# A change to a kernel

A Trainium2 kernel in raw Bass. Each change is traced through the code before it is run; then its result is given, and at the end why.

## The inputs

The reference program's inputs, by name, type and shape:

~~~text
x: float32 [8, 112, 256]
ctx_1024: float32 [8, 375, 256]
g_xattn: float32 [2]
g_ffn: float32 [2]
L0_xattn_Wq: float32 [256, 256]
L0_xattn_Wkv: float32 [256, 512]
L0_xattn_Wp: float32 [256, 256]
L0_xattn_bp: float32 [256]
L0_xattn_ln_g: float32 [16]
L0_xattn_ln_b: float32 [16]
L0_ffn_weight: float32 [256, 256]
L0_ffn_aux_weight1: float32 [256, 256]
L0_ffn_aux_weight2: float32 [256, 256]
L0_ffn_bias: float32 [256]
L1_xattn_Wq1: float32 [256, 512]
L1_xattn_Wk1: float32 [256, 512]
L1_xattn_Wv1: float32 [256, 512]
L1_xattn_Wk2: float32 [256, 512]
L1_xattn_Wv2: float32 [256, 512]
L1_xattn_Wo: float32 [512, 256]
L1_xattn_bo: float32 [256]
L1_ffn_gate_w: float32 [8, 256]
L1_ffn_gate_up_proj: float32 [8, 2048, 256]
L1_ffn_down_proj: float32 [8, 256, 1024]
~~~

## The kernel

This version passes the check below. Parts that the changes do not touch are left out, as marked.

~~~python
import itertools
import numpy as np
import concourse.bass as bass
from concourse import mybir
from contextlib import ExitStack
F = mybir.dt.float32
FR = mybir.dt.float32r
I32 = mybir.dt.int32
U32 = mybir.dt.uint32
ALU = mybir.AluOpType
ACT = mybir.ActivationFunctionType
AX = mybir.AxisListType
NB, NQ, NC, D = 8, 112, 375, 256
H0, H1 = 16, 8
NT = NB * NQ
# ... lines 16 to 21 stand in the diff
        self.entries, self.ordinal, self.total = [], {}, {}
    def put(self, stage, *i):
        self.total[stage] = self.total.get(stage, 0) + 1
        self.ordinal[(stage, *i)] = self.total[stage]
        self.entries.append((stage, *i))
    def n(self, stage, *i):
        return self.ordinal[(stage, *i)]
class Engine:
    def __init__(self, eng):
        self.eng, self.met = eng, [{}]
    def wait_ge(self, sem, value):
        if self.met[-1].get(sem.name, 0) < value:
            self.eng.wait_ge(sem, value)
            self.met[-1][sem.name] = value
# ... lines 36 to 40 left out
def f_(ap):
    return ap.bitcast(F)
# ... lines 43 to 49 left out
    if stage in ("wo", "f2"):
        return "res", i[0] % NB, 2 if stage == "f2" else 1 if i[0] < NB else 3
    if stage in ("kp", "v"):
# ... lines 53 to 91 left out
def attention_order():
# ... lines 93 to 95 left out
    def at(time, *entry):
# ... lines 97 to 105 left out
    for k, stage in enumerate(("ff0", "ff0c", "ff1", "ff1c", "ff2", "ff2c")):
        at((9.5, 11.7, 16.5, 19.7, 21.5, 24.7)[k], stage)
    for q in range(NQUAD):
        for d, stage in QUAD:
            at(TQ * q + d, stage, q)
    pair_at = [T1 + TP * p if p < NPAIR - 4 else T1 + TP * (NPAIR - 4) + TL * (p - NPAIR + 4) for p in range(NPAIR)]
    for b in range(NB):
        for d, stage, *i in PREP1 if b else FIRST1:
            at(pair_at[4 * max(b - 1, 0)] + d, stage, b, *i)
    for p, (n, f) in enumerate(PAIRED):
        last = n == 2 * NB - 1
        for d, stage in PAIR_LAST if last else PAIR:
            at(pair_at[p] + d, stage, n, f)
        if f == H1 // 2 - 1:
            for d, stage, *i in TAIL_LAST if last else TAIL1:
                at(pair_at[p] + d, stage, n if stage in ("aT", "wo") else n - NB, *i)
    at(T1 + 5, "rconst")
    for d, c in SPLIT:
        at(pair_at[NPAIR - 4] + d, "split", 0, c)
    for _, _, entry in sorted(timed):
        order.put(*entry)
    return order
def expert_order():
    order = Order()
    put = order.put
    for x in range(2):
        for c in range(3):
            put("load", x, c)
    put("pair", 0)
    put("ahead", 0)
    put("pair", 1)
    for c in range(3):
        put("load", 2, c)
    put("xin", 0)
    units = [(x, dc) for x in range(NE) for dc in range(4)]
    for i in range(len(units) + 2):
# ... lines 142 to 147 stand in the diff
                    put("pair", x + 2)
        if 1 <= i <= len(units):
            put("hid", *units[i - 1])
        if i >= 2:
            p, pdc = units[i - 2]
            put("down", p, pdc)
            if pdc == 3:
                put("sent", p)
                put("over", p)
                put("oversent", p)
                if p + 1 < NE:
                    put("ahead", p + 1)
                if p + 3 < NE:
# ... lines 161 to 168 stand in the diff
    ctx = ExitStack()
    with ctx:
        def sb(name, shape, dt=F):
            return ctx.enter_context(nc.sbuf_tensor(name, shape, dt))
        sems = {}
        def s(name):
            if name not in sems:
                sems[name] = ctx.enter_context(nc.semaphore("s_" + name))
            return sems[name]
        def overlay(size, *groups):
            made = {}
            for group in groups:
                with ExitStack() as own:
                    for name, n, dt in group:
                        made[name] = own.enter_context(nc.sbuf_tensor(name, [128, n], dt))
            sb(groups[0][0][0] + "_all", [128, size])
            return made
        ps = ctx.enter_context(nc.psum_tensor("ps", [128, 8, 512], F))
        ident = sb("ident", [128, 128])
        X = sb("X", [NQ, NB, D])
        XN = sb("XN", [NQ, NB, ROW])
        st = sb("st", [NQ, NB, 6])
        mv = sb("mv", [NQ, NB, 2])
        ve = sb("ve", [NQ, NB])
        rstd = sb("rstd", [NQ, NB])
        mhalf = sb("mhalf", [128, 48])
        gt = sb("gt", [128, 4])
        tg = sb("tg", [128, 4])
        w1n = ("Wq1", "Wk1", "Wv1", "Wk2", "Wv2")
        B = overlay(30720,
                    [("CT", 6000, F)] + [(n, 1024, F) for n in w1n] +
                    [("KT0", 1504, F), ("QA0", 448, F), ("QB0", 448, F), ("V00", 1536, F), ("ZT", 1032, F),
                     ("_0", 2776, F), ("KN0", 2048, F), ("KN1", 2048, F), ("kraw", 1024, F), ("KT1", 1504, F),
                     ("QA1", 448, F), ("QB1", 448, F), ("V01", 1536, F), ("GB", 512, F), ("_5", 1264, F), ("WO", 1024, F)],
# ... lines 203 to 214 left out
        CT, ZT = tile("CT", 128, 2, 3000), tile("ZT", 128, 4 * ROW)
# ... lines 216 to 227 left out
        WS, XGf = overlay(3584, [("WS", 3584, F)], [("XGf", 2048, FR)]).values()
        XTf, XTo = overlay(1792, [("XT", 1792, F)], [("XTo", 1536, FR)]).values()
# ... lines 230 to 234 left out
        GW = sb("GW", [128, 2, NE])
        bias = sb("bias", [NQ, 3, D])
        PF = sb("P", [128, 5120])
        P = PF[0:NQ, 0:2048].rearrange("p (a b) -> p a b", a=4)
        PT = PF[:, 2048:4736].rearrange("p (a b) -> p a b", a=6)
        PQ = PF[0:125, 1088:5120].rearrange("p (a b) -> p a b", a=3)
        nm = sb("nm", [NQ, 4])
        rsum = sb("rsum", [NQ, 4])
        rinv = sb("rinv", [NQ, 4])
        sq = sb("sq", [125, 2, 512])
        ss = sb("ss", [125, 2, 32])
        sv = sb("sv", [125, 2, 32])
        sr = sb("sr", [125, 2, 32])
        rd = sb("rd", [NQ, 16])
        ob, aw, aT = S2[:, 512:960], S2[0:NQ, 1024:1536], S2[:, 1536:1984]
        FT, FC = (S2[:, o:o + 512].rearrange("p (a b) -> p a b", a=2) for o in (2048, 2560))
        tt = sb("tt", [NQ, 2, D])
        G, Bt = (B["GB"][0:NQ, i * 256:(i + 1) * 256] for i in range(2))
        R = {n: sb("r_" + n, [NQ, NB, NE]) for n in ("p", "e1", "o1", "e2", "o2", "p2", "m", "t", "u")}
        r1 = {n: sb("q_" + n, [NQ, NB]) for n in ("mx", "z", "v1", "v2", "a", "b", "s1", "s2", "d")}
        i1, i2 = sb("i1", [NQ, NB], U32), sb("i2", [NQ, NB], U32)
        cnt = sb("cnt", [NQ, NE + 1], I32)
        dec = sb("dec", [NQ, NE])
        ebase = sb("ebase", [NQ, NE])
        base_ = sb("base", [NQ, 2, NE])
        ebi = sb("ebi", [NQ, 2, NE], I32)
# ... lines 261 to 271 stand in the diff
            return bass.IndirectOffsetOnAxis(ap=rows_i[:, x, t_:t_ + 1], axis=0)
        def scatter(e, rows, src):
            return e.indirect_dma_start(ys, rows, src, None)
# ... lines 275 to 281 left out
        YSo = PTf[:, 3072:3328]
# ... lines 283 to 314 left out
        def scores_of(n):
            return pair(n, H1 // 2)
        def first_layer_left(w, b):
# ... lines 318 to 324 stand in the diff
            return tile_.rearrange("p (h d) -> p h d", d=32)
        def tensor_attention(e, w):
            def take(*entry):
# ... lines 328 to 331 left out
            for stage, *i in order.entries:
# ... lines 333 to 387 left out
                elif stage == "S0":
# ... lines 389 to 395 left out
                    for g in range(4):
                        rows = slice(32 * g, 32 * g + 32)
# ... lines 398 to 407 left out
                elif stage == "st":
# ... lines 409 to 414 left out
                    for j, g in itertools.product(range(3), range(4)):
                        rows = slice(32 * g, 32 * g + 32)
# ... lines 417 to 502 left out
                elif stage == "S":
# ... lines 504 to 513 left out
                    for k, (qv, kv) in enumerate(((0, 0), (0, 1), (1, 0))):
                        for z in range(2):
                            rows = slice(64 * z, 64 * z + 64)
# ... lines 517 to 601 left out
                elif stage == "rt4":
                    b, = i
                    bk = take(stage, b)
                    w.wait_ge(s("rconst"), 7)
# ... lines 606 to 609 left out
        def tensor_experts(e, w):
# ... lines 611 to 617 left out
            for stage, *i in moe.entries:
                if stage == "xin":
# ... lines 620 to 624 left out
                    for t_ in range(2):
                        w.wait_ge(s(f"xg{2 * j + t_}"), 32 * (x // 2 + 1))
# ... lines 627 to 630 left out
                elif stage == "up":
                    x, dc = i
# ... lines 633 to 636 left out
                    for part in range(2):
                        for c2 in range(2):
                            for k in range(2):
                                o = k * 2048 + part * 1024 + (2 * dc + c2) * 128
                                w.wait_ge(*split_done(x, o // 1024))
# ... lines 642 to 645 left out
                elif stage == "down":
                    x, dc = i
                    u = 4 * x + dc
                    w.wait_ge(s("hid"), u + 1)
                    w.wait_ge(*split_done(x, 4 + dc // 2))
# ... lines 651 to 659 left out
                elif stage == "over":
                    x, = i
                    with e.If(count[x] > 256):
# ... lines 663 to 666 left out
                        w.wait_ge(s("xg4"), 32 * (x + 1))
# ... lines 668 to 670 left out
                elif stage == "far":
                    with e.If(count[NE] > 384):
                        w.met.append(dict(w.met[-1]))
                        for x in range(NE):
                            with e.If(count[x] > 384):
# ... lines 676 to 680 left out
                                for k in range(4):
                                    w.wait_ge(s("far_x"), 32 * (4 * x + k + 1))
# ... lines 683 to 686 left out
        def counts(e, w):
            w.wait_ge(s("cnt"), 1)
            return [e.value_load(cnt[0:1, x:x + 1], min_val=0, max_val=NT) for x in range(NE + 1)]
        def pairs_out(w, x):
            before = [pair_use[q] for q in moe.entries[:moe.entries.index(("over", x))] if q in pair_use]
            for k in range(3):
                w.wait_ge(s(f"pair{k}"), 1 + max(u // 3 for u in before if u % 3 == k))
        def sent_before(w, x, k):
# ... lines 695 to 701 stand in the diff
                if before:
                    e.wait_ge(sem, before)
                e.sem_inc(sem, by)
        def tensor_tile(e, w, W, k):
            pe, act, dve = s("tile_pe"), s("tile_act"), s("tile_dve")
# ... lines 707 to 729 left out
        def vector_start(e, w):
# ... lines 731 to 734 left out
            e.memset(ZT, 0.0).then_inc(s("dve0"), 1)
            e.memset(ps[:, 2:4, :], 0.0).then_inc(s("dve0"), 1)
            centre_weights(e, w, Wkv, "in_Wkv", PS_SET)
        def centre_weights(e, w, W, what, at):
            w.wait_ge(s(what), 16)
            for k in range(2):
                h = W[:, k, 0:256].rearrange("p (h d) -> p h d", d=16)
                e.tensor_reduce(S2[:, 0:16], h, AX.X, ALU.add).then_inc(s("dve0"), 1)
                w.wait_ge(s("dve0"), at + 1)
                e.tensor_scalar(S2[:, 16:32], S2[:, 0:16], 1.0 / 16, None, ALU.mult).then_inc(s("dve0"), 1)
                w.wait_ge(s("dve0"), at + 2)
                e.tensor_tensor(h, h, S2[:, 16:32].unsqueeze(2).to_broadcast([128, 16, 16]),
                                ALU.subtract).then_inc(s("dve0"), 1)
                at += 3
            w.wait_ge(s("dve0"), at)
        def vector_attention(e, w):
            for stage, *i in order.entries:
                if stage == "stats0":
                    b, = i
                    w.wait_ge(s("in_x" if b >= 2 else "in_x0"), 16)
                    e.bn_stats(st[:, b, :], X[:, b, :]).then_inc(s("stats0"), 1)
# ... lines 756 to 759 left out
                elif stage == "gain":
                    w.wait_ge(s("in_g"), 16)
                    w.wait_ge(s("in_bt"), 16)
                    e.scalar_tensor_tensor(Bt, G, 4.0, Bt, ALU.mult, ALU.mult).then_inc(s("dve0"), 1)
                    w.wait_ge(s("dve0"), Q_SET + 1)
                    e.scalar_tensor_tensor(G, G, 4.0, G, ALU.mult, ALU.mult).then_inc(s("dve0"), 1)
                elif stage == "stats":
# ... lines 767 to 769 left out
                    e.bn_stats(st[:, b, :], X[:, b, :]).then_inc(s("stats"), 1)
                    w.wait_ge(s("stats"), k - 1)
                    e.bn_aggr(mv[:, b, :], st[:, b, :]).then_inc(s("stats"), 1)
                elif stage == "norm":
# ... lines 774 to 778 left out
                    e.tensor_scalar(XN[:, b, 0:D], X[:, b, :], mv[:, b, 0:1], rstd[:, b:b + 1], ALU.subtract,
                                    ALU.mult).then_inc(s("norm"), 1)
                elif stage == "kss":
# ... lines 782 to 786 left out
                    e.tensor_reduce(ss[:, p, :], sq[:, p, :].rearrange("p (h d) -> p h d", d=16), AX.X,
                                    ALU.add).then_inc(s("kss"), 1)
                elif stage == "ksc":
# ... lines 790 to 798 left out
                    e.tensor_tensor(out_, kraw[:, p, :].rearrange("p (h d) -> p h d", d=16),
                                    sr[:, p, :].unsqueeze(2).to_broadcast([125, 32, 16]), ALU.mult).then_inc(s("ksc"), 1)
# ... lines 801 to 808 left out
                elif stage == "k1c":
# ... lines 810 to 815 left out
                    e.tensor_tensor(KK[buf][:, 2 * f + 1, 0:487], ps[:, bk, 0:487], f_(KK[buf][:, 2 * f, 0:487]),
                                    ALU.subtract).then_inc(bank_sem("k1", b, f), 1)
                elif stage == "q1c":
# ... lines 819 to 821 left out
                    e.scalar_tensor_tensor(QL[buf][:, 1, :, :], ps[:, bk, 0:448].rearrange("p (f n) -> p f n", f=4),
                                           0.125, f_(QL[buf][:, 0, :, :]), ALU.mult,
                                           ALU.subtract).then_inc(bank_sem("q1", b), 1)
# ... lines 825 to 848 left out
                elif stage == "aw":
# ... lines 850 to 856 left out
                    e.tensor_tensor(aw[:, 0:256].rearrange("p (h d) -> p h d", d=16), pv[:, :, 0:16],
                                    rd[:, :].unsqueeze(2).to_broadcast([NQ, 16, 16]),
                                    ALU.mult).then_inc(bank_sem("obT", b), 1)
                elif stage == "res":
                    b, r = i
                    src = ("f2", b) if r == 2 else ("wo", b if r == 1 else NB + b)
                    bi, gi = ((0, 0), (1, 2), (2, 1))[r - 1]
                    w.wait_ge(s(f"in_b{bi}"), 16)
                    w.wait_ge(s(src[0]), o_(*src))
                    e.tensor_tensor(tt[:, b % 2, :], ps[0:NQ, bank(*src), 0:256], bias[:, bi, :],
                                    ALU.add).then_inc(bank_sem(*src), 1)
                    if r != 2:
                        w.wait_ge(s("act0"), 1)
                        for sem_, v in emptied(src):
                            w.wait_ge(sem_, v)
                        e.scalar_tensor_tensor(X[:, b, :], tt[:, b % 2, :], tg[0:NQ, gi:gi + 1], X[:, b, :],
                                               ALU.mult, ALU.add).then_inc(s("radd"), 1)
                elif stage == "radd":
                    b, = i
# ... lines 876 to 882 stand in the diff
        radd_order = [(x[1], x[2] if x[0] == "res" else 2) for x in order.entries
                      if x[0] == "radd" or x[0] == "res" and x[2] != 2]
        def radd_value(b, r):
            return radd_order.index((b, r)) + 1
        def keys_copy(e, w, b, j):
# ... lines 888 to 892 left out
            src = ps[:, bank("spk", b, j), 0:500].rearrange("p (g n) -> p g n", g=4)
            if j == 2:
                t = e.activation(dst, src, ACT.Copy)
            else:
                t = e.tensor_copy(dst, src)
            t.then_inc(bank_sem("spk", b, j), 1)
        def pt_copy(e, w, n, f, z):
# ... lines 900 to 906 left out
            dst, src = PT[0:125, 2 * (p % 3) + z, 0:wd], ps[0:125, 2 + z, 0:wd]
            if z == 0:
                e.activation(dst, src, ACT.Copy).then_inc(s("pt_act"), 1)
            else:
                e.tensor_copy(dst, src).then_inc(s("pt_dve"), 1)
        def vector_route(e, w, stage, b):
# ... lines 913 to 915 left out
            if stage == "rt1":
                bk = bank("rt0", b)
                w.wait_ge(s("rt0"), b + 1)
                e.tensor_reduce(q["mx"], ps[0:NQ, bk, 0:8], AX.X, ALU.max).then_inc(s("rmax"), 1)
                w.wait_ge(s("rmax"), b + 1)
                e.tensor_scalar(r["t"], ps[0:NQ, bk, 0:8], q["mx"], None, ALU.subtract).then_inc(bank_sem("rt0", b), 1)
            elif stage == "rt2":
                w.wait_ge(s("rexp"), b + 1)
                e.tensor_reduce(q["z"], r["u"], AX.X, ALU.add).then_inc(s("rchain"), 1)
# ... lines 925 to 927 left out
                e.tensor_scalar(r["p"], r["u"], q["d"], None, ALU.mult).then_inc(s("rchain"), 1)
                w.wait_ge(s("rconst"), 4)
                first_of(e, w, c + 3, r["p"], q["v1"], r["e1"], q["a"], r["o1"])
                w.wait_ge(s("rchain"), c + 7)
                e.scalar_tensor_tensor(r["p2"], r["o1"], -2.0, r["p"], ALU.mult, ALU.add).then_inc(s("rchain"), 1)
            elif stage == "rt3":
                first_of(e, w, c + 8, r["p2"], q["v2"], r["e2"], q["b"], r["o2"])
                w.wait_ge(s("rchain"), c + 12)
                e.tensor_tensor(r["m"], r["o1"], r["o2"], ALU.add).then_inc(s("rchain"), 1)
            elif stage == "rt4":
                e.tensor_tensor(q["s1"], q["v1"], q["v2"], ALU.add).then_inc(s("rchain"), 1)
# ... lines 939 to 941 left out
                for to, v in ((XN, "v1"), (XN2, "v2")):
                    e.scalar_tensor_tensor(to[:, b, D:D + 1], q[v], q["s2"], tg[0:NQ, 3:4], ALU.mult,
                                           ALU.mult).then_inc(s("rchain"), 1)
            else:
                k, j, bk = b % 2, 1 - b % 2, bank("rt4", b)
                w.wait_ge(s("rt4"), b + 1)
                if b == 0:
                    w.wait_ge(s("rconst"), 5)
# ... lines 950 to 952 left out
                e.tensor_tensor(r["u"], ps[0:NQ, bk, 0:8], base_[:, k, :], ALU.add).then_inc(s("rchain"), 1)
                e.tensor_tensor(base_[:, j, :], ps[0:NQ, bk, 8:16], base_[:, k, :],
                                ALU.add).then_inc(bank_sem("rt4", b), 1)
                at = c + 18
                for oh, s_, i_ in ((r["o1"], q["a"], i1), (r["o2"], q["b"], i2)):
                    w.wait_ge(s("rchain"), at)
                    e.tensor_tensor(r["t"], r["u"], oh, ALU.mult).then_inc(s("rchain"), 1)
                    w.wait_ge(s("rchain"), at + 1)
                    e.tensor_reduce(s_, r["t"], AX.X, ALU.add).then_inc(s("rchain"), 1)
                    w.wait_ge(s("rchain"), at + 2)
                    e.tensor_copy(i_[:, b:b + 1], s_).then_inc(s("rchain"), 1)
                    at += 3
        def first_of(e, w, at, src, v, eq, mx, oh):
            w.wait_ge(s("rchain"), at)
            e.tensor_reduce(v, src, AX.X, ALU.max).then_inc(s("rchain"), 1)
            w.wait_ge(s("rchain"), at + 1)
            e.scalar_tensor_tensor(eq, src, v, dec[:, :], ALU.is_equal, ALU.mult).then_inc(s("rchain"), 1)
            w.wait_ge(s("rchain"), at + 2)
            e.tensor_reduce(mx, eq, AX.X, ALU.max).then_inc(s("rchain"), 1)
            w.wait_ge(s("rchain"), at + 3)
            e.tensor_scalar(oh, eq, mx, None, ALU.is_equal).then_inc(s("rchain"), 1)
        def vector_experts(e, w):
# ... lines 975 to 977 left out
            e.tensor_tensor(R["t"][:, 0, :], base_[:, 0, :], ebase[:, :], ALU.subtract).then_inc(s("cnt0"), 1)
            w.wait_ge(s("cnt0"), 1)
            e.tensor_copy(cnt[:, 0:NE], R["t"][:, 0, :]).then_inc(s("cnt0"), 1)
            e.tensor_reduce(r1["d"][:, 0:1], R["t"][:, 0, :], AX.X, ALU.max).then_inc(s("cnt0"), 1)
            w.wait_ge(s("cnt0"), 3)
            e.tensor_copy(cnt[:, NE:NE + 1], r1["d"][:, 0:1]).then_inc(s("cnt"), 1)
# ... lines 984 to 992 stand in the diff
                    w.wait_ge(s("xina"), x + 1)
                    e.tensor_tensor(XGT[:, j, 1, :], ps[:, PAIRS[u % 3][0], :], f_(XGT[:, j, 0, :]),
                                    ALU.subtract).then_inc(s(f"pair{u % 3}"), 1)
                elif stage == "up":
                    x, dc = i
                    u, n = pair_use[(stage, x, dc)], 4 * x + dc
                    w.wait_ge(s("up"), n + 1)
                    w.wait_ge(s("silu"), n + 1)
                    e.tensor_tensor(H32[:, n % 2, :], SG[:, n % 2, :], ps[:, PAIRS[u % 3][1], :],
# ... lines 1002 to 1012 stand in the diff
                elif stage == "down" and i[1] == 3:
                    x, k = i[0], 2 * (i[0] % 2)
                    w.wait_ge(s("down"), 2 * (4 * x + 3) + 1)
                    if x >= 2:
                        w.wait_ge(s(f"y{k}"), 16 * (x // 2))
                    e.tensor_scalar(YS[:, k, :], ps[:, 5, 0:256], weight(x, 0), None, ALU.mult).then_inc(s("yc0"), 1)
                elif stage == "over":
                    x, = i
                    with e.If(count[x] > 256):
                        w.met.append(dict(w.met[-1]))
# ... lines 1023 to 1028 stand in the diff
                        for x in range(NE):
                            with e.If(count[x] > 384):
                                w.met.append(dict(w.met[-1]))
                                for c in range(6):
                                    cs = slice(c * 1024, (c + 1) * 1024)
                                    w.wait_ge(s("far_wh"), 6 * x + c + 1)
# ... lines 1035 to 1060 stand in the diff
            e.tensor_tensor(XGTo[:, 1, :], ps[:, 5, 0:256], f_(XGTo[:, 0, :]), ALU.subtract).then_inc(dve, 1)
            for q in range(2):
                w.wait_ge(pe, 6 * k + 2 + q)
                w.wait_ge(act, 6 * k + 2 + q)
                e.tensor_tensor(HS[:, q * 512:(q + 1) * 512], SG[:, q, :], ps[:, 2 * q + 1, :], ALU.mult).then_inc(dve, 1)
            for q, bk in ((0, 4), (1, 7)):
                o = slice(q * 512, (q + 1) * 512)
                w.wait_ge(act, 6 * k + 4 + q)
                e.tensor_tensor(HTo[1][:, o], ps[:, bk, :], f_(HTo[0][:, o]), ALU.subtract).then_inc(dve, 1)
        def split_low(e, w, x, c):
# ... lines 1071 to 1083 stand in the diff
            e.dma_start(G, A["lng16"].partition_broadcast(NQ)).then_inc(s("in_g"), 16)
            e.dma_start(Bt, A["lnb16"].partition_broadcast(NQ)).then_inc(s("in_bt"), 16)
            e.dma_start(gt[:, 0:2], A["g_xattn"].partition_broadcast(128)).then_inc(s("in_gx"), 16)
# ... lines 1087 to 1090 left out
        def scalar_attention(e, w):
            for stage, *i in order.entries:
                if stage == "xtc":
                    b, r = i
                    w.wait_ge(s("xt"), o_("xt", b, r))
                    e.activation(XT[:, :, b * NQ:(b + 1) * NQ],
# ... lines 1097 to 1103 stand in the diff
                    w.wait_ge(s("kp"), o_("kq", b, p))
                    w.wait_ge(s("dve0"), PS_SET)
                    if b:
# ... lines 1107 to 1143 left out
                elif stage in ("ff0c", "ff1c", "ff2c"):
                    src = stage[:3]
                    dst = {"ff0": FT, "ff1": FC, "ff2": FW[0]}[src]
                    w.wait_ge(s(src), 1)
                    w.wait_ge(s("dve0"), Q_SET)
                    e.activation(dst, ps[:, bank(src), :].rearrange("p (a b) -> p a b", a=2),
                                 ACT.Copy).then_inc(bank_sem(src), 1)
# ... lines 1151 to 1159 left out
                elif stage == "q1c":
                    b, = i
                    n, buf, bk = NB + b, b % 2, bank("q1", b)
                    w.wait_ge(s("q1"), b + 1)
                    if b >= 2:
# ... lines 1165 to 1171 stand in the diff
                    b, j = i
                    n, rows = NB + b, NQ if j == 0 else 125
                    w.wait_ge(s("v1"), o_("v1", b, j))
# ... lines 1175 to 1178 left out
                    e.activation(VV[b % 2][0:rows, j, :], ps[0:rows, bank("v1", b, j), :],
# ... lines 1180 to 1220 left out
        def scalar_experts(e, w):
# ... lines 1222 to 1226 left out
            for stage, *i in moe.entries:
# ... lines 1228 to 1237 left out
                elif stage == "up":
                    x, dc = i
# ... lines 1240 to 1257 left out
                elif stage == "over":
                    x, = i
                    with e.If(count[x] > 256):
                        w.met.append(dict(w.met[-1]))
                        pairs_out(w, x)
                        if x:
                            w.wait_ge(s("tile_y"), 16 * x)
                        scalar_tile(e, w, x, x)
                        w.met.pop()
                    skipped(e, s("tile_act"), 6 * x, 6)
                elif stage == "far":
                    with e.If(count[NE] > 384):
                        w.met.append(dict(w.met[-1]))
                        for x in range(NE):
# ... lines 1272 to 1282 left out
                            with e.Else():
                                e.wait_ge(s("tile_act"), 6 * (NE + 4 * x))
                                e.sem_inc(s("tile_act"), 24)
                                if x:
                                    e.wait_ge(s("far_wh"), 6 * x)
                                e.sem_inc(s("far_wh"), 6)
                        w.met.pop()
        def scalar_tile(e, w, k, x):
# ... lines 1291 to 1300 left out
            e.activation(YSo, ps[:, 6, 0:256], ACT.Copy, scale=weight(x, 2)).then_inc(act, 1)
# ... lines 1302 to 1307 left out
        def pool_start(e, w):
            e.memset(ident[:, :], 0.0).then_inc(s("pool0"), 1)
            w.wait_ge(s("pool0"), 1)
            e.affine_select(out=ident[:, :], in_=ident[:, :], compare_op=ALU.not_equal, fill=1.0, base=0,
                            pattern=[[-1, 128]], channel_multiplier=1).then_inc(s("pool0"), 1)
            e.memset(mhalf[:, :], -0.5).then_inc(s("pool0"), 1)
            e.memset(YSo, 0.0).then_inc(s("pool0"), 1)
# ... lines 1315 to 1321 left out
        def pool_attention(e, w):
            for stage, *i in order.entries:
                if stage == "rs0":
                    bs = slice(1, NB) if i[0] else slice(0, 1)
                    w.wait_ge(s("stats0"), 2 * bs.stop)
                    e.tensor_scalar(ve[:, bs], mv[:, bs, 1], EPS, None, ALU.add).then_inc(s("rstd0"), 1)
                    w.wait_ge(s("rstd0"), 2 * i[0] + 1)
                    e.tensor_tensor(rstd[:, bs], ve[:, bs], mhalf[0:NQ, bs], ALU.pow).then_inc(s("rstd0"), 1)
                elif stage == "stats":
# ... lines 1331 to 1333 left out
                    e.tensor_scalar(ve[:, b:b + 1], mv[:, b, 1:2], EPS, None, ALU.add).then_inc(s("rstd"), 1)
# ... lines 1335 to 1337 left out
                elif stage == "kss":
# ... lines 1339 to 1342 left out
                    e.tensor_scalar(sv[:, p, :], ss[:, p, :], 1.0 / 16, EPS, ALU.mult, ALU.add).then_inc(s("sr"), 1)
# ... lines 1344 to 1347 left out
                elif stage == "qaff":
# ... lines 1349 to 1354 left out
                    e.tensor_tensor(qn[:, :, 0:16], qn[:, :, 0:16], g, ALU.mult).then_inc(s("qaff"), 1)
                    w.wait_ge(s("qaff"), 3 * b + 2)
                    e.tensor_tensor(qn[:, :, 0:16], qn[:, :, 0:16], be, ALU.add).then_inc(s("qaff"), 1)
                elif stage == "rconst":
                    e.iota(ebi[:, 0, :], pattern=[[NT, NE]], base=0, channel_multiplier=0).then_inc(s("rconst"), 1)
                    e.iota(ebi[:, 1, :], pattern=[[-1, NE]], base=NE, channel_multiplier=0).then_inc(s("rconst"), 1)
                    w.wait_ge(s("rconst"), 1)
                    e.tensor_copy(ebase[:, :], ebi[:, 0, :]).then_inc(s("rconst"), 1)
                    w.wait_ge(s("rconst"), 2)
                    e.tensor_copy(dec[:, :], ebi[:, 1, :]).then_inc(s("rconst"), 1)
                    w.wait_ge(s("rconst"), 3)
                    e.tensor_copy(base_[:, 0, :], ebase[:, :]).then_inc(s("rconst"), 1)
                    w.wait_ge(s("ksc"), order.total["ksc"])
                    e.memset(ones[:, :], 1.0).then_inc(s("rconst"), 1)
                    w.wait_ge(s("rconst"), 6)
                    e.affine_select(out=tri[:, :], in_=ones[:, :], compare_op=ALU.is_ge, fill=0.0, base=-1,
                                    pattern=[[1, NQ]], channel_multiplier=-1).then_inc(s("rconst"), 1)
# ... lines 1372 to 1384 stand in the diff
                    for z in range(2):
# ... lines 1386 to 1409 stand in the diff
                        scatter(e, result_rows(x, t_), YS[:, k, :]).then_inc(s(f"y{k}"), 16)
# ... lines 1411 to 1417 stand in the diff
                        w.met.append(dict(w.met[-1]))
# ... lines 1419 to 1433 stand in the diff
            def pk(name):
                return A[name].rearrange("(k p) n -> p k n", p=128)
            e.dma_start(Wkv[:, :, :], pk("L0_xattn_Wkv")).then_inc(s("in_Wkv"), 16)
            e.dma_start(X[:, 0:2, :], A["x"][0:2].rearrange("b p d -> p b d")).then_inc(s("in_x0"), 16)
# ... lines 1438 to 1440 left out
            e.dma_start(X[:, 2:NB, :], A["x"][2:NB].rearrange("b p d -> p b d")).then_inc(s("in_x"), 16)
# ... lines 1442 to 1450 left out
            e.dma_start(GW[:, :, :], pk("gate_wT")).then_inc(s("in_GW"), 16)
        def sync_attention(e, w):
            w.wait_ge(s("dve0"), ZT_SET)
# ... lines 1454 to 1460 stand in the diff
                    x, c = i
                    w.wait_ge(s("v1"), order.total["v1"])
                    if x == 1:
# ... lines 1464 to 1471 left out
                    src = A["dwnT"][x] if c == 2 else A["gupT"][x, :, c * 2048:(c + 1) * 2048]
                    e.dma_start(WR[x % 3][:, c * 2048:(c + 1) * 2048], src).then_inc(s(f"wg{x % 3}{c}"), 16)
                elif stage == "pair":
                    x, = i
                    w.wait_ge(s("scatter"), 32 * NB)
                    for t_ in range(2):
# ... lines 1478 to 1480 left out
                        row = x * NT + t_ * 128
                        e.dma_start(XG[:, k, :], xs[row:row + 128, 0:D]).then_inc(s(f"xg{k}"), 16)
                        e.dma_start(EX[:, x, t_, :], xs[row:row + 128, D:ROW]).then_inc(s(f"xg{k}"), 16)
                elif stage == "ahead":
                    x, = i
                    if x >= 1:
                        w.wait_ge(s("xg4"), 32 * x)
                        w.wait_ge(s("tile_pe"), 6 * (x - 1) + 1)
                    row = x * NT + 256
                    e.dma_start(XG[:, 4, :], xs[row:row + 128, 0:D]).then_inc(s("xg4"), 16)
# ... lines 1491 to 1496 stand in the diff
                        for x in range(NE):
                            with e.If(count[x] > 384):
                                w.met.append(dict(w.met[-1]))
                                w.wait_ge(s("down"), 8 * NE)
                                w.wait_ge(s("xg4"), 32 * NE)
                                w.wait_ge(s("tile_pe"), 6 * NE)
                                sent_before(w, x, 0)
                                for c in range(3):
                                    src = A["dwnT"][x] if c == 2 else A["gupT"][x, :, c * 2048:(c + 1) * 2048]
                                    e.dma_start(WR[0][:, c * 2048:(c + 1) * 2048], src).then_inc(s("far_w"), 16)
                                for k in range(4):
                                    row = x * NT + 384 + 128 * k
                                    sent_before(w, x, k)
                                    e.dma_start(XG[:, 4, :], xs[row:row + 128, 0:D]).then_inc(s("far_x"), 16)
                                    e.dma_start(EX[:, x, 2, :], xs[row:row + 128, D:ROW]).then_inc(s("far_x"), 16)
                                w.met.pop()
                            with e.Else():
                                if x:
                                    e.wait_ge(s("far_x"), 128 * x)
                                    e.wait_ge(s("far_w"), 48 * x)
# ... lines 1517 to 1532 stand in the diff
        @block.sync
        def _(e):
            w = Engine(e)
# ... lines 1536 to 1585 left out
~~~

## The check

Each version is built for the chip and then run in the instruction-level simulator with its race detector on. The run must end, and the outputs must be finite and agree with the reference within bounds. A version can fail by a data race, a semaphore race, a deadlock, NaN or inf, wrong values, a read of memory that it has not written, or a refusal by the build. The simulator fills memory that was never written with NaN and refuses most reads of bytes that still belong to an earlier tile. The race detector takes semaphore waits and drains, with what follows from them, as order. Queue order serves between TensorE's matmuls and transposes, except in the row-tile case below; on another engine it does not order a compute instruction's write after an earlier compute instruction's read, whatever the distance. It also counts as data races, when nothing orders them, two engines on one PSUM bank and 32-partition quadrant, reads included; two matmuls from different row tiles of one tiling mode into one bank and quadrant; and two Pool instructions in which different Q7 cores both read or both write the same 16 partitions, the cores being counted from each operand's start partition. A wait on an engine's compute instruction covers its earlier compute instructions. Most reads of SBUF or PSUM bytes last written under another tensor's name are refused, padding included.

## Change 1, to the kernel above

~~~diff
--- before.py
+++ after.py
@@ -16,6 +16,7 @@
 NE, NI = 8, 1024
 KT1 = [(0, 112), (112, 125), (237, 125), (362, 125)]
 EPS = 1e-5
+LAST, FAR, ZERO_ROWS = 2 * NT, 3 * NT, 4608
 ROW = D + 2
 class Order:
     def __init__(self):
@@ -142,6 +143,8 @@
         if i < len(units):
             x, dc = units[i]
             put("up", x, dc)
+            if dc == 0 and x:
+                put("split", x, 5)
             if dc == 2 and x + 1 < NE:
                 put("xin", x + 1)
                 if x + 2 < NE:
@@ -161,8 +164,9 @@
                     for c in range(3):
                         put("load", p + 3, c)
         if i < len(units) and dc >= 1 and x + 1 < NE:
-            put("split", x + 1, 2 * dc - 2)
-            put("split", x + 1, 2 * dc - 1)
+            for c in ((0, 1), (2,), (3, 4))[dc - 1]:
+                put("split", x + 1, c)
+    put("sum")
     put("far")
     return order
 def build(nc, A, out):
@@ -261,11 +265,14 @@
         tri, ones = sq[0:NQ, 0, 0:NQ], sq[0:NQ, 1, 0:NQ]
         XN2 = B["_2"][0:NQ, 0:NB * ROW].rearrange("p (a b) -> p a b", a=NB)
         EX = sb("EX", [128, NE, 3, 2])
-        own, own_i, rows_f, rows_i = (sb(n, [128, NE, 3], d) for n, d in
-                                      (("own", F), ("own_i", I32), ("rows_f", F), ("rows_i", I32)))
+        own, rows_e, rows_f, rows_g, own_i, rows_i = (sb(n, [128, NE, 3], I32 if n[-1] == "i" else F) for n in
+                                              ("own", "rows_e", "rows_f", "rows_g", "own_i", "rows_i"))
+        choice_i = sb("choice_i", [NQ, 2, NB], I32)
+        own_far, token = sb("own_far", [128, NE]), sb("token", [128, 2, 3])
         Y2 = B["WR2"][0:NQ, 0:NB * 512].rearrange("p (b c d) -> p b c d", b=NB, c=2)
+        Y7 = B["WR2"][0:NQ, NB * 512:NB * 768].rearrange("p (b d) -> p b d", b=NB)
         xs = nc.dram_tensor("xs", [NE * NT, ROW], F).ap()
-        ys = nc.dram_tensor("ys", [2 * NT + NE * 3 * 128 + 1, D], F).ap()
+        ys = nc.dram_tensor("ys", [ZERO_ROWS + NE * 3 * 128, D], F).ap()
         def weight(x, t_):
             return EX[:, x, t_, 0:1]
         def result_rows(x, t_):
@@ -318,7 +325,7 @@
             w.wait_ge(s("st"), 4 * (NB - 1 + b))
             w.wait_ge(s("av0"), 4 * (NB - 1 + b))
         def split_done(x, c):
-            return s("wl_pool" if c % 2 else "wl_dve"), 3 * x + c // 2 + 1
+            return s("wl"), 6 * x + c + 1
         ONES_SET, PS_SET, ZT_SET, KV_SET, Q_SET, G_SET = 2, 5, 4, 11, 17, 19
         ID_SET, MH_SET, V0_SET, KN1_SET = 2, 3, 8, 10
         def heads(tile_):
@@ -695,7 +702,7 @@
             if k:
                 w.wait_ge(s(f"far_y{x}"), 16 * k)
             else:
-                w.wait_ge(s("tile_y"), 16 * NE)
+                w.wait_ge(s("last_y"), 16)
                 w.wait_ge(s("far_done"), x)
         def skipped(e, sem, before, by):
             with e.Else():
@@ -876,7 +883,7 @@
                     w.wait_ge(s("rtanh"), b + 1)
                     e.scalar_tensor_tensor(X[:, b, :], tt[:, b % 2, :], tg[0:NQ, 2:3], X[:, b, :],
                                            ALU.mult, ALU.add).then_inc(s("radd"), 1)
-                elif stage == "split" and i[1] % 2 == 0:
+                elif stage == "split":
                     split_low(e, w, *i)
                 elif stage in ("rt1", "rt2", "rt3", "rt4", "rt5"):
                     vector_route(e, w, stage, *i)
@@ -984,9 +991,7 @@
             count = counts(e, w)
             for stage, *i in moe.entries:
                 if stage == "split":
-                    x, c = i
-                    if c % 2 == 0:
-                        split_low(e, w, x, c)
+                    split_low(e, w, *i)
                 elif stage == "xin":
                     x, = i
                     u, j = pair_use[(stage, x)], x % 2
@@ -1002,11 +1007,6 @@
                                     ALU.mult).then_inc(s(f"pair{u % 3}"), 1)
                 elif stage == "hid":
                     x, n = i[0], 4 * i[0] + i[1]
-                    if i[1] == 1:
-                        for k in (2 * (x % 2), 2 * (x % 2) + 1):
-                            w.wait_ge(s(f"xg{k}"), 32 * (x // 2 + 1))
-                        w.wait_ge(s("xg4"), 32 * (x + 1))
-                        rows_of(e, w, x, slice(0, 3), 2 * x)
                     w.wait_ge(s("hhi"), n + 1)
                     e.tensor_tensor(HT[:, n % 3, 1, :], H32[:, n % 2, :], f_(HT[:, n % 3, 0, :]),
                                     ALU.subtract).then_inc(s("hid"), 1)
@@ -1023,6 +1023,8 @@
                         vector_tile(e, w, x)
                         w.met.pop()
                     skipped(e, s("tile_dve"), 5 * x, 5)
+                elif stage == "sum":
+                    add_by_choice(e, w, "in_y", "comb")
                 elif stage == "far":
                     with e.If(count[NE] > 384):
                         w.met.append(dict(w.met[-1]))
@@ -1035,26 +1037,16 @@
                                     e.tensor_tensor(WL[0][:, cs], WR[0][:, cs], f_(WH[0][:, cs]),
                                                     ALU.subtract).then_inc(s("far_wl"), 1)
                                 for k in range(4):
-                                    w.wait_ge(s("far_x"), 32 * (4 * x + k + 1))
-                                    rows_of(e, w, x, slice(2, 3), 2 * (NE + 4 * x + k))
                                     vector_tile(e, w, NE + 4 * x + k)
                                 w.met.pop()
                             with e.Else():
-                                e.wait_ge(s("rows"), 2 * (NE + 4 * x))
-                                e.sem_inc(s("rows"), 8)
                                 e.wait_ge(s("tile_dve"), 5 * (NE + 4 * x))
                                 e.sem_inc(s("tile_dve"), 20)
                                 if x:
                                     e.wait_ge(s("far_wl"), 6 * x)
                                 e.sem_inc(s("far_wl"), 6)
+                        add_by_choice(e, w, "far_in", "comb_far")
                         w.met.pop()
-        def rows_of(e, w, x, t, at):
-            given = EX[:, x, t, 1].bitcast(I32)
-            w.wait_ge(s("rconst"), 11)
-            e.scalar_tensor_tensor(rows_f[:, x, t], given, 0.0, own[:, x, t], ALU.is_equal,
-                                   ALU.mult).then_inc(s("rows"), 1)
-            w.wait_ge(s("rows"), at + 1)
-            e.tensor_tensor(rows_i[:, x, t], rows_f[:, x, t], given, ALU.add).then_inc(s("rows"), 1)
         def vector_tile(e, w, k):
             pe, act, dve = s("tile_pe"), s("tile_act"), s("tile_dve")
             w.wait_ge(act, 6 * k + 1)
@@ -1071,13 +1063,19 @@
             cs = slice(c * 1024, (c + 1) * 1024)
             w.wait_ge(s("wh"), 6 * x + c + 1)
             e.tensor_tensor(WL[x % 3][:, cs], WR[x % 3][:, cs], f_(WH[x % 2][:, cs]),
-                            ALU.subtract).then_inc(split_done(x, c)[0], 1)
+                            ALU.subtract).then_inc(s("wl"), 1)
+        def add_by_choice(e, w, sem, done):
+            w.wait_ge(s(sem), 16 * NB)
+            for c in range(2):
+                for b in range(NB):
+                    if c:
+                        w.wait_ge(s(done), b + 1)
+                    e.tensor_tensor(X[:, b, :], X[:, b, :], Y2[:, b, c, :], ALU.add).then_inc(s(done), 1)
+            w.wait_ge(s(done), 2 * NB)
         def vector_combine(e, w):
             for b in range(NB):
-                w.wait_ge(s(f"in_y{b}"), 16)
-                for c in range(2):
-                    w.wait_ge(s("comb"), 2 * b + c)
-                    e.tensor_tensor(X[:, b, :], X[:, b, :], Y2[:, b, c, :], ALU.add).then_inc(s("comb"), 1)
+                w.wait_ge(s(f"in_l{b}"), 16)
+                e.tensor_tensor(X[:, b, :], X[:, b, :], Y7[:, b, :], ALU.add).then_inc(s("last"), 1)
         def scalar_start(e, w):
             e.dma_start(CT[:, :, 0:375], A["ctxT"].rearrange("(k p) n -> p k n", p=128)[:, :, 0:375]).then_inc(s("in_ct0"), 16)
             e.dma_start(Wq0[:, :, :], A["L0_xattn_Wq"].rearrange("(k p) n -> p k n", p=128)).then_inc(s("in_Wq"), 16)
@@ -1097,7 +1095,7 @@
                                  ps[:, bank("xt", b, r), 0:2 * NQ].rearrange("p (k n) -> p k n", k=2),
                                  ACT.Copy).then_inc(bank_sem("xt", b, r), 1)
                     if r == 3:
-                        w.wait_ge(s("rconst"), 9)
+                        w.wait_ge(s("rconst"), 10)
                         e.activation(XN2[:, b, 0:D], XN[:, b, 0:D], ACT.Copy).then_inc(s("xn2"), 1)
                 elif stage == "kq":
                     b, p = i
@@ -1165,7 +1163,7 @@
                         w.wait_ge(s("scores"), scores_of(n - 2))
                     else:
                         first_layer_left(w, b)
-                        w.wait_ge(s("zero_xs"), 16 * 14)
+                        w.wait_ge(s("zero"), 16 * (14 + ZERO_ROWS // 512))
                     e.activation(QL[buf][:, 0, :, :], ps[:, bk, 0:448].rearrange("p (f n) -> p f n", f=4), ACT.Copy,
                                  scale=0.125).then_inc(s("q1a"), 1)
                 elif stage == "v1c":
@@ -1372,13 +1370,19 @@
                     w.wait_ge(s("qt2"), NQUAD)
                     w.wait_ge(s("spk"), order.total["spk"])
                     w.wait_ge(s("spq"), NB)
+                    e.iota(choice_i[:, :, :], pattern=[[NT, 2], [NQ, NB]], base=1,
+                           channel_multiplier=1).then_inc(s("rconst"), 1)
+                    w.wait_ge(s("rconst"), 8)
                     for k, to in enumerate((XN, XN2)):
-                        e.iota(to[:, :, D + 1:ROW].bitcast(I32), pattern=[[NQ, NB], [0, 1]], base=1 + k * NT,
-                               channel_multiplier=1).then_inc(s("rconst"), 1)
-                    e.iota(own_i[:, :, :], pattern=[[384, NE], [128, 3]], base=1 + 2 * NT,
+                        e.tensor_copy(to[:, :, D + 1:ROW], choice_i[:, k, :]).then_inc(s("rconst"), 1)
+                    e.iota(own_i[:, 0:NE - 1, :], pattern=[[384, NE - 1], [128, 3]], base=ZERO_ROWS,
                            channel_multiplier=1).then_inc(s("rconst"), 1)
-                    w.wait_ge(s("rconst"), 10)
+                    e.iota(own_i[:, NE - 1, :], pattern=[[128, 3]], base=ZERO_ROWS + 384 * (NE - 1) - LAST,
+                           channel_multiplier=1).then_inc(s("rconst"), 1)
+                    w.wait_ge(s("rconst"), 12)
                     e.tensor_copy(own[:, :, :], own_i[:, :, :]).then_inc(s("rconst"), 1)
+                    w.wait_ge(s("rconst"), 13)
+                    e.tensor_scalar(own_far[:, :], own[:, :, 2], -float(FAR), None, ALU.add).then_inc(s("rconst"), 1)
                 elif stage == "sc":
                     p = pair(*i)
                     w.wait_ge(s("rinv"), p + 1)
@@ -1386,24 +1390,41 @@
                         k = 2 * (p % 2) + z
                         e.tensor_scalar(P[:, k, 0:487], P[:, k, 0:487], rinv[:, k:k + 1], None,
                                         ALU.mult).then_inc(s("psc"), 1)
-                elif stage == "split" and i[1] % 2:
-                    split_low(e, w, *i)
                 elif stage == "rt5":
                     b, = i
                     w.wait_ge(s("norm"), o_("norm", b, 3))
-                    w.wait_ge(s("zero_xs"), 16 * 14)
+                    w.wait_ge(s("zero"), 16 * (14 + ZERO_ROWS // 512))
                     w.wait_ge(s("xn2"), b + 1)
                     for z, (i_, rows) in enumerate(((i1, XN), (i2, XN2))):
                         w.wait_ge(s("rchain"), 24 * b + 21 + 3 * z)
                         e.indirect_dma_start(xs, bass.IndirectOffsetOnAxis(ap=i_[:, b:b + 1], axis=0), rows[:, b, :],
                                              None).then_inc(s("scatter"), 16)
+        def rows_of(e, w, x):
+            given, n = EX[:, x, :, 1], 4 * x
+            for k in (2 * (x % 2), 2 * (x % 2) + 1):
+                w.wait_ge(s(f"xg{k}"), 32 * (x // 2 + 1))
+            w.wait_ge(s("xg4"), 32 * (x + 1))
+            w.wait_ge(s("rconst"), 14)
+            if x == NE - 1:
+                e.tensor_scalar(token[:, 0, :], given, float(NT), -float(NT), ALU.is_gt, ALU.mult).then_inc(s("rows"), 1)
+                w.wait_ge(s("rows"), n + 1)
+                e.tensor_tensor(token[:, 1, :], token[:, 0, :], given, ALU.add).then_inc(s("rows"), 1)
+                w.wait_ge(s("rows"), n + 2)
+                given, n = token[:, 1, :], n + 2
+            e.tensor_scalar(rows_e[:, x, :], given, 0.0, None, ALU.is_equal).then_inc(s("rows"), 1)
+            w.wait_ge(s("rows"), n + 1)
+            e.tensor_tensor(rows_f[:, x, :], rows_e[:, x, :], own[:, x, :], ALU.mult).then_inc(s("rows"), 1)
+            w.wait_ge(s("rows"), n + 2)
+            e.tensor_tensor(rows_g[:, x, :], rows_f[:, x, :], given, ALU.add).then_inc(s("rows"), 1)
+            w.wait_ge(s("rows"), n + 3)
+            e.tensor_scalar(rows_i[:, x, :], rows_g[:, x, :], float(LAST if x == NE - 1 else 0), None,
+                            ALU.add).then_inc(s("rows"), 1)
+            w.wait_ge(s("rows"), n + 4)
         def pool_experts(e, w):
             for stage, *i in moe.entries:
-                if stage == "split" and i[1] % 2:
-                    split_low(e, w, *i)
-                elif stage == "sent":
+                if stage == "sent":
                     x, = i
-                    w.wait_ge(s("rows"), 2 * x + 2)
+                    rows_of(e, w, x)
                     for t_ in range(2):
                         k = 2 * (x % 2) + t_
                         w.wait_ge(s(f"yc{t_}"), x + 1)
@@ -1411,7 +1432,7 @@
                 elif stage == "oversent":
                     x, = i
                     w.wait_ge(s("tile_act"), 6 * (x + 1))
-                    scatter(e, result_rows(x, 2), YSo).then_inc(s("tile_y"), 16)
+                    scatter(e, result_rows(x, 2), YSo).then_inc(s("tile_y" if x < NE - 1 else "last_y"), 16)
                 elif stage == "far":
                     count = counts(e, w)
                     with e.If(count[NE] > 384):
@@ -1419,15 +1440,31 @@
                         for x in range(NE):
                             with e.If(count[x] > 384):
                                 w.met.append(dict(w.met[-1]))
+                                given = EX[:, x, 2:3, 1]
                                 for k in range(4):
-                                    n = NE + 4 * x + k
-                                    w.wait_ge(s("rows"), 2 * (n + 1))
-                                    w.wait_ge(s("tile_act"), 6 * (n + 1))
+                                    n = 4 * x + k
+                                    w.wait_ge(s("far_x"), 32 * (n + 1))
+                                    e.tensor_scalar(rows_e[:, x, 2:3], given, 0.0, None,
+                                                    ALU.is_equal).then_inc(s("far_rows"), 1)
+                                    w.wait_ge(s("far_rows"), 4 * n + 1)
+                                    e.tensor_tensor(rows_f[:, x, 2:3], rows_e[:, x, 2:3], own_far[:, x:x + 1],
+                                                    ALU.mult).then_inc(s("far_rows"), 1)
+                                    w.wait_ge(s("far_rows"), 4 * n + 2)
+                                    e.tensor_tensor(rows_g[:, x, 2:3], rows_f[:, x, 2:3], given,
+                                                    ALU.add).then_inc(s("far_rows"), 1)
+                                    w.wait_ge(s("far_rows"), 4 * n + 3)
+                                    e.tensor_scalar(rows_i[:, x, 2:3], rows_g[:, x, 2:3], float(FAR), None,
+                                                    ALU.add).then_inc(s("far_rows"), 1)
+                                    w.wait_ge(s("far_rows"), 4 * n + 4)
+                                    w.wait_ge(s("tile_act"), 6 * (NE + n + 1))
                                     scatter(e, result_rows(x, 2), YSo).then_inc(s(f"far_y{x}"), 16)
                                 w.wait_ge(s(f"far_y{x}"), 64)
                                 e.sem_inc(s("far_done"), 1)
                                 w.met.pop()
                             with e.Else():
+                                if x:
+                                    e.wait_ge(s("far_rows"), 16 * x)
+                                e.sem_inc(s("far_rows"), 16)
                                 e.sem_inc(s("far_done"), 1)
                         w.met.pop()
         def sync_start(e, w):
@@ -1454,7 +1491,10 @@
             w.wait_ge(s("sc0"), 8)
             dz = xs.rearrange("(p r) d -> p (r d)", p=128)
             for k in range(14):
-                e.dma_start(dz[:, k * 4 * ROW:(k + 1) * 4 * ROW], ZT).then_inc(s("zero_xs"), 16)
+                e.dma_start(dz[:, k * 4 * ROW:(k + 1) * 4 * ROW], ZT).then_inc(s("zero"), 16)
+            for k in range(ZERO_ROWS // 512):
+                e.dma_start(ys[512 * k:512 * (k + 1), :].rearrange("(p r) d -> p (r d)", p=128),
+                            ZT[:, 0:4 * D]).then_inc(s("zero"), 16)
         def sync_experts(e, w):
             for stage, *i in moe.entries:
                 if stage == "load":
@@ -1491,6 +1531,11 @@
                     e.dma_start(EX[:, x, 2, :], xs[row:row + 128, D:ROW]).then_inc(s("xg4"), 16)
                 elif stage == "over" and i[0] == 0:
                     count = counts(e, w)
+                elif stage == "sum":
+                    for k in range(4):
+                        w.wait_ge(s(f"y{k}"), 16 * ((NE - k // 2) // 2))
+                    w.wait_ge(s("tile_y"), 16 * (NE - 1))
+                    by_choice(e, 1, "in_y")
                 elif stage == "far":
                     with e.If(count[NE] > 384):
                         w.met.append(dict(w.met[-1]))
@@ -1517,16 +1562,21 @@
                                 e.sem_inc(s("far_x"), 128)
                                 e.sem_inc(s("far_w"), 48)
                         w.wait_ge(s("far_done"), NE)
+                        w.wait_ge(s("comb"), 2 * NB)
+                        by_choice(e, 1 + FAR, "far_in")
                         w.met.pop()
+        def by_choice(e, at, sem):
+            for b in range(NB):
+                src = ys[at:at + 2 * NT, :].rearrange("(c t) d -> t c d", c=2)[b * NQ:(b + 1) * NQ]
+                e.dma_start(Y2[:, b, :, :], src).then_inc(s(sem), 16)
         def sync_combine(e, w):
             for k in range(4):
                 w.wait_ge(s(f"y{k}"), 16 * (NE // 2))
-            w.wait_ge(s("tile_y"), 16 * NE)
+            w.wait_ge(s("last_y"), 16)
             for b in range(NB):
-                src = ys[1:1 + 2 * NT, :].rearrange("(c t) d -> t c d", c=2)[b * NQ:(b + 1) * NQ]
-                e.dma_start(Y2[:, b, :, :], src).then_inc(s(f"in_y{b}"), 16)
+                e.dma_start(Y7[:, b, :], ys[1 + LAST + b * NQ:1 + LAST + (b + 1) * NQ, :]).then_inc(s(f"in_l{b}"), 16)
             for b in range(NB):
-                w.wait_ge(s("comb"), 2 * (b + 1))
+                w.wait_ge(s("last"), b + 1)
                 e.dma_start(out[b, :, :], X[:, b, :]).then_inc(s("out"), 16)
             w.wait_ge(s("out"), 16 * NB)
         block = ctx.enter_context(nc.Block())
~~~

### Trace

1. The hunks, in order.
 - Constants LAST=1792, FAR=2688, ZERO_ROWS=4608.
 - Expert order: `split` chunk 5 moves behind `up x,0`; the others go (0,1), (2), (3,4); `sum` is added.
 - Buffers rows_e, rows_g, choice_i, own_far, token, Y7; ys has 7680 rows.
 - `wl` replaces wl_pool and wl_dve; all splits go to VectorE.
 - `last_y` is used for expert 7's overflow scatter.
 - `rows_of` moves from VectorE to Pool, also in far.
 - The combine becomes add_by_choice (Y2) plus Y7.
 - rconst counts go to 14; `zero` goes to 368.
 - Sync zeroes ys and gets `sum`, by_choice and a new tail.

2. Row ranges. Tokens are 1+896k+112b+p, so 1..1792. For x<7 a real row goes to its token, and padding goes to 4608+384x+128t+p, at most 4608+2304+383=7295. For x=7, `is_gt` 896 times -896 folds tokens to 1..896, padding stays 0, and adding LAST gives 1793..2688. Padding there is 5504+128t+p+1792 = 7296..7679, the last row of ys. Far rows are 2689..4480. All three data ranges lie below 4608, which 9 DMAs of 512 rows clear. One token picks expert 7 at most once, so folding causes no duplicate. All values are exact in fp32.

3. Far padding of x=7: own_far = 5504+256+p-2688 = 3072+p, plus FAR = 5760+p. Does that hit another expert's rows? It equals 4608+384*3+p, the padding of x=3, t=0. That scatter counted on y2, and Sync waits y2 >= 48 in `sum` before it issues any far_x load, which Pool waits for. The bytes are never read, and the writes are ordered.

4. Zeroing. ZT is 4*258=1032 wide and the source is `ZT[:, 0:4 * D]`, 1024. Each block is 128 partitions of 4 rows. Total 14+9=23 DMAs, 368. Pool waits 368 in rt5 before every ys scatter, so the clears come first.

5. rconst. Passing count 7, choice_i 8, two copies 9 and 10, two iotas 11 and 12, own 13, own_far 14. The waits at 8, 12 and 13 precede their readers; ScalarE's wait is 10; rows_of waits 14. Scattered rows have columns 0..255, 256 and 257 all written under their own name. The xs padding holds 0.0, so `is_equal` 0.0 finds it.

6. Operand form: `to[:, :, D + 1:ROW]` is [112,8,1], while `choice_i[:, k, :]` is [112,8]. Would the builder object? Both walk 8 elements per partition, with legal int32 to fp32 conversion on Pool in SBUF. The printed lines show no shape rule; this stays a small doubt. The other new Pool operations have matching operands, none in PSUM.

7. rows sequence. x=0 waits 1..4, x=3 waits 13..16, x=7 waits 29..34 with n moved to 30. Each dependent operation waits on the one before, as the Trainium skill's GPSIMD page asks when other cores' writes may be read. Loads: xg{k} at 32*(x//2+1), xg4 at 32*(x+1), covering the EX DMAs.

8. The removed VectorE block took its xg waits with it. Who orders the read `weight(x, 0)` in `down`? PE's xin waits xg{2j+t_} at 32*(x//2+1), which counts the EX DMA too, and VectorE waits `down` from PE. The order survives. In far, the first wait of vector_tile is on ScalarE's first step, which follows PE, which waits far_x.

9. Splits. wl counts: x=1 chunks 0..4 give 7..11 and chunk 5 gives 12 behind up(1,0). PE's `up` needs chunks 0..3, at most 6x+4, and down dc=0,1 needs 6x+5, all placed during x-1. down dc=2 needs 6x+6, two units later. All engines walk the same list, and each chunk is placed ahead of the work that waits for it, so no cycle arises. The counts stay sequential because x+1's chunks begin only at dc=1. x=0 uses the attention entries; VectorE now takes all six. ScalarE's split lines and the load waits are left out.

10. Sync `sum`. y0,y1 >= 64 cover x=0,2,4,6; y2,y3 >= 48 cover x=1,3,5. Can x=7 fill 48 early? For k=2 the VectorE line waits y2 >= 16*3 before writing YS, so x=7's scatter follows. k=3 is in left-out lines. tile_y 112 counts exactly seven scatters, since x=7 now uses last_y, so no intermediate value can be met by the eighth.

11. DRAM overlap: by_choice reads 1..1792 while x=7's scatters may be in flight. Their rows are 1793..2688 and 7296..7679. Is the destination counted as all of ys? The passing code already issues the t=0 and t=1 scatters one after the other with no wait for the first between, both naming ys, so a whole-tensor rule would have flagged those. By rows, the sets are disjoint.

12. Y2 and Y7 fill WR2: 8*512=4096, then 2048 up to 6144, the width loads use. WR2's last weights are x=5's; their splits and x=5's matmuls precede down of x=6, and `sum` waits y0 >= 64 behind it. The far path loads WR[0] only and rewrites Y2 after comb >= 16.

13. Sums. in_y must reach 128 = all eight DMAs. comb goes 1..8 for c=0; c=1, b waits b+1, then comb 16 before anything else touches X. Far repeats this on comb_far. Then in_l{b} per batch, last b+1, and the out DMA. Y7 waits every y at 64 and last_y 16. The contributions of x<=6, far and x=7 are each added once.

14. Far counters: far_rows waits 4n+1..4n+4 with n=4x+k; Else adds 16. For x=1 after a skipped x=0: far_x is 128 and the wait is 160. rows_i is rewritten only after far_x, which Sync issues after far_y 16k or last_y, so the scatter's index read is over. tile_act 6*(NE+n+1) equals the former value.

15. Space grows by some 300 bytes per partition; the semaphores grow by five, with no printed total.

16. No fault stands. The riskiest new access is the Y2 read of ys beside expert 7's scatters, closed by the LAST offset and by `16 * ((NE - k // 2) // 2)` with the separate last_y. The remaining doubts are the size-1 dimension in the token copy and the left-out waits. The forecast is a pass.

Verdict before the run: it passes the check (chance of passing: 77 in 100).

### Result

The version passed the check.

## Why change 1 passed

A near version failed with a semaphore race:

~~~text
SemaphoreRace: Pool (I-1188) increments semaphore 151:s_tile_y from 112 to 128 and is not ordered after SP (I-294)'s wait for it >= 112, which can be met by Pool (I-1161) (incremented it to 112) and also by this update: on hardware the wait may pass after either.
~~~

From that version to this one:

~~~diff
--- before.py
+++ after.py
@@ -703,5 +703,5 @@
                 w.wait_ge(s(f"far_y{x}"), 16 * k)
             else:
-                w.wait_ge(s("tile_y"), 16 * NE)
+                w.wait_ge(s("last_y"), 16)
                 w.wait_ge(s("far_done"), x)
         def skipped(e, sem, before, by):
@@ -1433,5 +1433,5 @@
                     x, = i
                     w.wait_ge(s("tile_act"), 6 * (x + 1))
-                    scatter(e, result_rows(x, 2), YSo).then_inc(s("tile_y"), 16)
+                    scatter(e, result_rows(x, 2), YSo).then_inc(s("tile_y" if x < NE - 1 else "last_y"), 16)
                 elif stage == "far":
                     count = counts(e, w)
@@ -1573,5 +1573,5 @@
             for k in range(4):
                 w.wait_ge(s(f"y{k}"), 16 * (NE // 2))
-            w.wait_ge(s("tile_y"), 16 * NE)
+            w.wait_ge(s("last_y"), 16)
             for b in range(NB):
                 e.dma_start(Y7[:, b, :], ys[1 + LAST + b * NQ:1 + LAST + (b + 1) * NQ, :]).then_inc(s(f"in_l{b}"), 16)
~~~

The early sum is the fragile place. On Sync, `w.wait_ge(s("tile_y"), 16 * (NE - 1))` asks for 112 while Pool still has expert 7's overflow scatter to issue. The line that keeps it right is `"tile_y" if x < NE - 1 else "last_y"`. `tile_y` then receives seven increments of 16, and the eighth goes to `last_y`, which `sync_combine` and `sent_before` await.

In the near version all eight used `tile_y`. The message reports the step from 112 to 128 (I-1188, likely expert 7's scatter) as not ordered after SP's wait for 112, which it could also meet. ScalarE's `w.wait_ge(s("tile_y"), 16 * x)` would hold expert 7 back, but it stands only inside `e.If(count[x] > 256)`. The `skipped` path waits on `tile_act` alone, and Pool scatters on both paths.

The deciding rule comes from the message: an update ordered neither after a wait nor after the increments that the wait counted must not be able to meet it. The Trainium skill's DMA page gives the chip side: engine completions of two DMAs in flight on one semaphore can fill a count before the earlier has landed (not run here).

The data side rests on rows. The sum reads 1 to 1792, while expert 7 writes 1793 to 2688 and padding 7296 to 7679. For `y2` and `y3` the sum waits for 48; VectorE's printed wait `16 * (x // 2)`, 48 at x=7, holds `y2`'s next scatter back.

The trace in hindsight. The forecast was right, and step 10 decided it: "no intermediate value can be met by the eighth" is what the near message shows. It does not mention that the ScalarE wait on `tile_y` covers only the taken branch.

Step 9 is false in "two units later": chunk 5 is placed at trip 4x and `down` of dc=2 at trip 4x+4, four later; its conclusion stands. Step 14 names "far_y 16k or last_y" and leaves out a direct cover: for x below 7 the `oversent` scatter, which reads `rows_i[:, x, 2]`, counts on `tile_y`, and Sync's wait for 112 covers it.

The pass settles the size-1 dimension of step 6, the row-wise overlap of step 11 and the space and semaphores of step 15, for the build and simulator. Step 10 left `y3` on left-out lines; steps 9 and 16 also name such lines.

To carry over. When a change adds an earlier wait for part of a DMA semaphore's count, check on every branch that the later increments are ordered after that wait, or are held until the awaited count has been reached (as `y2`'s are here), or go to another semaphore, and that the rows read early are disjoint from those still being written.
